# A change to a kernel

A Trainium2 kernel in raw Bass. Each change is traced through the code before it is run; then its result is given, and at the end why.

## The inputs

From the reference program:

~~~python
kernel_name = 'mk_xattn_ffn_d2_seqx_r8_5f6793'
~~~

The reference program's inputs, by name, type and shape:

~~~text
x: float32 [2, 256, 512]
ctx_4096: float32 [2, 512, 512]
mask_BxSxS2_ff0: float32 [2, 256, 512]
L0_xattn_x1_scale: float32 [1]
L0_xattn_x1_zp: float32 [1]
L0_xattn_x2_scale: float32 [1]
L0_xattn_x2_zp: float32 [1]
L0_ffn_w_gate: float32 [1376, 512]
L0_ffn_w_up: float32 [1376, 512]
L0_ffn_w_down: float32 [512, 1376]
L1_xattn_wq: float32 [512, 4096]
L1_xattn_wk: float32 [512, 1024]
L1_xattn_wv: float32 [512, 1024]
L1_xattn_wo: float32 [4096, 512]
L1_ffn_gate_w: float32 [1376, 512]
L1_ffn_up_w: float32 [1376, 512]
L1_ffn_down_w: float32 [512, 1376]
L1_ffn_gate_scale: float32 []
L1_ffn_up_scale: float32 []
L1_ffn_down_scale: float32 []
~~~

## The kernel

This version passes the check below. Parts that the changes do not touch are left out, as marked.

~~~python
from contextlib import ExitStack
import numpy as np
import concourse.bass as bass
from concourse import mybir
ALU = mybir.AluOpType
ACT = mybir.ActivationFunctionType
AX = mybir.AxisListType
F32 = mybir.dt.float32
F32R = mybir.dt.float32r
BF16 = mybir.dt.bfloat16
FP8 = mybir.dt.float8e4
U32 = mybir.dt.uint32
U16 = mybir.dt.uint16
I32 = mybir.dt.int32
P = 128
BATCH, SEQ, D, CTX = 2, 256, 512, 512
TOK = BATCH * SEQ
NT = TOK // P
KD = D // P
CTOK = BATCH * CTX
NCT = CTOK // P
NH, NKV, DH = 32, 8, 128
INTER = 1376
# ... lines 24 to 29 stand in the diff
NCH = NFULL + 1
CH = MXT * D
ROW_BANKS = [4, 5, 0, 7]
HALF_BANK = (0, 4)
STEPS = (
# ... lines 35 to 39 left out
    ([("v", 5, 1), ("k", 4, 0)], [("k", 4, 1)]),
    ([("v", 6, 0), ("v", 6, 1)], [("v", 7, 0)]),
# ... lines 42 to 48 stand in the diff
EXP_MASK = 0x7F800000
ROUND = 1.5 * 2.0 ** 23
LIFT = 2.0 ** 22
FLOOR = 1.5 * 2.0 ** 20
# ... lines 53 to 58 stand in the diff
NUNIT = NH * BATCH // 2
NTILE = 4
# ... lines 61 to 67 left out
def after(eng, sem, value):
    if isinstance(value, int) and value <= 0:
        return
    eng.wait_ge(sem, value)
def first_keys(g):
    return isinstance(g, int) and g == 0
def within(index, count):
    return not isinstance(index, int) or 0 <= index < count
def build(nc, x, ctx_rows, ctx_cols, mask, scalars, ident, rope_k, rope_q, mxw, mxw_last,
          wk, wv, wq, wo, gate_w, up_w, down_w, k_scr, v_scr, out):
    with ExitStack() as ctx:
        def sem(name):
            return ctx.enter_context(nc.semaphore(name))
        def sb(name, shape, dt, scope=ctx):
            return scope.enter_context(nc.sbuf_tensor(name, shape, dt))
        ps = ctx.enter_context(nc.psum_tensor("ps", [P, 8 * 512], F32))
        psb = ps[:].bitcast(BF16)
        def bank(n, cols=512):
# ... lines 86 to 90 left out
        def bank16(n, cols):
            return psb[:, n * 1024:n * 1024 + cols]
# ... lines 93 to 96 left out
        idb = sb("idb", [P, P], BF16)
# ... lines 98 to 105 left out
        with ExitStack() as a:
# ... lines 107 to 110 left out
            v_st = sb("v_st", [P, NSLOT, 512], F32, a)
            mx_raw = sb("mx_raw", [P, NRAW, CH], F32, a)
# ... lines 113 to 119 stand in the diff
            q1 = sb("q1", [P, NT, D], BF16, a)
            q1T = sb("q1T", [P, NT, KD, P], BF16, a)
# ... lines 122 to 124 left out
            f6_e = sb("f6_e", [P, 2, 64], F32, a)
# ... lines 126 to 129 left out
            with ExitStack() as b:
                silu0 = sb("silu0", [P, 2, 512], F32, b)
                int0 = sb("int0", [P, IPAD], F32, b)
                f6 = sb("f6", [P, NT * D], FP8, b)
                f6c = sb("f6c", [P, NT * D], BF16, b)
                int_q = sb("int_q", [P, 2, IPAD], BF16, b)
                int_T = sb("int_T", [P, 2, IPAD], BF16, b)
# ... lines 137 to 177 left out
        mx_in = [sem(f"mx_in{i}") for i in range(NRAW)]
# ... lines 179 to 187 left out
        l0_sums, l0_read = sem("l0_sums"), sem("l0_read")
        l0_factors, l0_shared, l0_added = sem("l0_factors"), sem("l0_shared"), sem("l0_added")
        mx_peak, mx_expo = sem("mx_peak"), sem("mx_expo")
        mx_lifted, mx_added = sem("mx_lifted"), sem("mx_added")
        mx_scale, mx_scaled, mx_rounded = sem("mx_scale"), sem("mx_scaled"), sem("mx_rounded")
        mx_free = sem("mx_free")
        mx_ready = sem("mx_ready")
# ... lines 195 to 202 left out
        intq_ready, intq_turned, intT_ready = sem("intq_ready"), sem("intq_turned"), sem("intT_ready")
        down_sums, ffn0_done = sem("down_sums"), sem("ffn0_done")
        xh_turned, xth_ready, xtl_ready = sem("xh_turned"), sem("xth_ready"), sem("xtl_ready")
# ... lines 206 to 233 left out
        def keys_out(i, b):
            return k_copied, 2 * i + b + 1
# ... lines 236 to 246 left out
        def _(sp):
            def mx_load(i):
                after(sp, mx_free, 2 * (i - NRAW + 1))
                if i == NFULL:
                    sp.dma_start(mx_raw[:, i % NRAW, 0:D], mxw_last).then_inc(mx_in[i % NRAW], 16)
# ... lines 252 to 277 left out
            def chunk_turn(i):
                n = 1 if i == NFULL else MXT
                sp.wait_ge(mx_ready, 2 * NFULL + 1 if i == NFULL else 2 * i + 2)
# ... lines 281 to 395 left out
            for i, b in LATE_KEYS[:4]:
                key_store(i, b)
# ... lines 398 to 404 stand in the diff
            with sp.Fori(1, NKV - 1) as g:
                for u in range(4):
                    unit(4 * g + u, u, g)
            for c in range(2):
                for m, w in enumerate((gate_w, up_w, down_w)):
# ... lines 410 to 412 left out
            def ffn_load(c, p):
                if within(c, NI):
                    after(sp, fw_split, 2 * c - 2)
                    for m, w in enumerate((gate_w, up_w, down_w)):
                        sp.dma_start(ffn_raw[:, p, m], w[bass.ds(c, 1)].rearrange("o p c -> (o p) c")).then_inc(fw_in[p], 16)
            with sp.Fori(0, (NI - 3) // 2) as it:
                for j in range(2):
                    ffn_load(2 * it + 2 + j, j)
            ffn_load(NI - 1, (NI - 1) % 2)
# ... lines 422 to 426 left out
        def _(pe):
# ... lines 428 to 433 left out
            def attention0(b):
                if b == 0:
                    pe.wait_ge(consts_ready, 2)
                    pe.wait_ge(q1T_in, 16)
                pe.wait_ge(q2_ready, b + 1)
                n = take(("l", b, 0))
                for k in range(KD):
                    last = mm(bank(n), ones[:], q2[:, 4 * b + k], start=(k == 0), stop=(k == KD - 1))
                last.then_inc(l0_sums, 1)
                for t in range(2):
                    n = take(("l", b, t + 1))
                    for k in range(KD):
                        last = mm(bank(n), q1T[:, 2 * b + t, k], q2[:, 4 * b + k], start=(k == 0), stop=(k == KD - 1))
                    last.then_inc(l0_sums, 1)
            def key_part(i, b, n, parts):
                for k in parts:
                    last = mm(bank(n), wk_sb[:, i % 2, k], ctxT[:, k, b * CTX:(b + 1) * CTX], start=(k == 0), stop=(k == KD - 1))
                if parts[-1] == KD - 1:
                    last.then_inc(k_sums, 1)
# ... lines 453 to 456 left out
            def first_values():
                units = STEPS[0][0]
                for k in range(KD):
                    pe.wait_ge(ctxT0_in[k], 16)
                    pe.wait_ge(wv0_in[k], 16)
                    for unit in units:
                        i = unit[1]
                        last = mm(bank(rotating(unit)), ctxT[:, k, i * P:(i + 1) * P], wv_sb[:, k, 0:512], start=(k == 0), stop=(k == KD - 1))
                        if k == KD - 1:
                            last.then_inc(v_sums, 1)
# ... lines 467 to 471 left out
            def values(i, h, n):
                if (i, h) == (0, 1):
                    pe.wait_ge(wv1_in, 16)
                for k in range(KD):
                    last = mm(bank(n), ctxT[:, k, i * P:(i + 1) * P], wv_sb[:, k, h * 512:(h + 1) * 512], start=(k == 0), stop=(k == KD - 1))
                last.then_inc(v_sums, 1)
# ... lines 478 to 494 left out
            def gate_up_slice(t, c):
                lo, hi = slices[c]
                n = 3 * t + c
                if n == 0:
                    for i in range(2 * NI // MXT + 1):
                        pe.wait_ge(WT_in[i], 16)
                    pe.wait_ge(*keys_out(5, 0))
# ... lines 502 to 505 left out
                w = (hi - lo) * P
                for m in range(2):
                    for k in range(KD):
                        last = mm(bank(4 + 2 * (n % 2) + m, w).rearrange("p (t c) -> p t c", c=P), q1T[:, t, k],
                                  WT[:, m * NI + lo:m * NI + hi, k * P:(k + 1) * P], start=(k == 0), stop=(k == KD - 1))
                last.then_inc(gu_sums, 1)
# ... lines 512 to 521 stand in the diff
                i, b = LATE_KEYS[n]
                if parts[0] == 0:
                    pe.wait_ge(wk_in[i % 2], 16 * (i // 2 + 1))
                    if n == 0:
                        pe.wait_ge(mx_free, 2 * NFULL)
                    if n == 1:
                        pe.wait_ge(inter_ready, 3 * NT)
# ... lines 529 to 537 stand in the diff
                if t == 0:
                    for i in range(2 * NI // MXT + 1, NCH):
                        pe.wait_ge(WT_in[i], 16)
                if t == 1:
# ... lines 542 to 547 stand in the diff
            gate_up(0)
            gate_up(1)
            gate_up_slice(2, 0)
            late_keys(0, range(2, 4))
# ... lines 552 to 554 left out
            turn_inter(0)
            gate_up(3)
            turn_inter(1)
            down(0)
            down(1)
# ... lines 560 to 574 stand in the diff
                        if t == NT - 1:
                            last.then_inc(xh_turned, 1)
            def three(out_ap, left, right, first, final):
                mm(out_ap, left[0], right[0], start=first, stop=False)
# ... lines 579 to 586 stand in the diff
                b, n, pair, hh = u % 2, 4 * U + j, (u // 2) % 2, j // 2
                if u < 2 and j == 0:
# ... lines 589 to 592 left out
                if isinstance(U, int) and n == 1:
                    pe.wait_ge(*keys_out(*LATE_KEYS[3]))
                cols = slice(b * SEQ + (j % 2) * P, b * SEQ + (j % 2) * P + P)
                three(bank(j % 2), [qt[:, pair, hh, s, cols] for s in range(2)], [kt[:, s, b] for s in range(2)],
                      True, True).then_inc(scores, 1)
            def turn_probs(U, u, j):
                V, v, i = (U, u, j - 3) if j == 3 else (U - 1, (u - 1) % 4, j + 1)
                if not within(V, NUNIT):
                    return
# ... lines 602 to 609 stand in the diff
            def weigh(U, u, j, g):
                V, v, k = (U - 1, (u - 1) % 4, 0) if j == 3 else (U - 2, (u - 2) % 4, j + 1)
                if not within(V, NUNIT):
                    return
                b = v % 2
# ... lines 615 to 620 stand in the diff
                             k == 0, k == 3)
                if k == 3:
                    last.then_inc(pv_sums, 1)
            def query(U, u, j):
# ... lines 625 to 627 left out
                if j == 1:
                    pe.wait_ge(wq_split, H + 1)
                    after(pe, q_cosed, H - 1 if isinstance(H, int) and H <= 4 else H)
                steps = [(k, l, r) for k in range(KD) for l, r in ((0, 0), (0, 1), (1, 0))]
                for n in range(4 * j - 4, 4 * j):
                    k, l, r = steps[n]
                    if isinstance(H, int) and H == 0 and n == 0:
                        pe.wait_ge(*keys_out(*LATE_KEYS[1]))
                    if isinstance(H, int) and H == 0 and (l, r) == (0, 0):
                        pe.wait_ge(xtl_ready, k + 1)
                    last = mm(query_bank(H), wq_sb[:, par, l, k], xt[:, r, k], start=(n == 0), stop=(n == 11))
                if j == 3:
                    last.then_inc(q_sums, 1)
            def project(U, u, j):
# ... lines 642 to 649 left out
                if hh == 0:
                    after(pe, proj_added, 2 * V)
                    if not isinstance(V, int) or V < NUNIT - 2:
                        after(pe, proj_added, 2 * V + i)
                last = three(project_bank(V, i), [oT[:, v % 2, s, hh * SEQ + i * P:hh * SEQ + (i + 1) * P] for s in range(2)],
                             [wo_sb[:, pair, hh, s] for s in range(2)], hh == 0, hh == 1)
                if hh == 1:
                    last.then_inc(proj_sums, 1)
            def unit(U, u, g):
                for j in range(4):
                    if j % 2 == 1:
                        project(U, u, j)
                    score(U, u, j, g)
# ... lines 663 to 670 stand in the diff
                unit(U, U % 4, U // 4)
            with pe.Fori(1, NKV - 1) as g:
# ... lines 673 to 683 left out
            def turn_batch(b):
                pe.wait_ge(ln_ready, 3 * NT + 2 * b + 2)
                for k in range(KD):
                    for t in range(2):
                        lo = (k % 2) * SEQ + t * P
                        last = nc.tensor.transpose(bank(HALF_BANK[b] + k // 2)[:, lo:lo + P],
                                                   xhat[:, 2 * b + t, k * P:(k + 1) * P], idf[:])
                    if k % 2 == 1:
                        last.then_inc(xh_turned, 1)
            def gate_up1_batch(c, b, parts):
                pe.wait_ge(fw_split, 2 * c + 1)
                cols = slice(b * SEQ, (b + 1) * SEQ)
                for m, ks in parts:
                    done = (g1_sums, u1_sums)[m]
                    for k in ks:
                        if c == 0 and m == 0:
                            pe.wait_ge(xtl_ready, KD + 2 * b + k // 2 + 1)
                        last = three(bank(2 * m + c)[:, cols], [fw[c][:, m, s, k * P:(k + 1) * P] for s in range(2)],
                                     [xt_again[:, s, k, cols] for s in range(2)], k == 0, k == KD - 1)
                    if b == 1 and ks[-1] == KD - 1:
                        last.then_inc(done, 1)
            def gate_up1(c, p):
                pe.wait_ge(fw_split, 2 * c + 1)
                after(pe, int1_ready, c - 1)
                for m, done in ((0, g1_sums), (1, u1_sums)):
                    for k in range(KD):
                        last = three(bank(2 * m + p), [fw[p][:, m, s, k * P:(k + 1) * P] for s in range(2)],
                                     [xt_again[:, s, k] for s in range(2)], k == 0, k == KD - 1)
                    last.then_inc(done, 1)
            def down1(c, p):
                pe.wait_ge(fw_split, 2 * c + 2)
                pe.wait_ge(int1_split, c + 1)
                for t in range(NT):
                    last = three(bank(4 + t), [int1s[:, p, s, t * P:(t + 1) * P] for s in range(2)],
                                 [fw[p][:, 2, s] for s in range(2)], isinstance(c, int) and c == 0, isinstance(c, int) and c == NI - 1)
                    last.then_inc(d1_sums, 1)
# ... lines 720 to 739 left out
        def _(act):
            copy = nc.scalar.copy
# ... lines 742 to 745 left out
            def copy_keys(i, b):
                act.wait_ge(k_sums, 2 * i + b + 1)
                seq = 2 * i + b
                slot = seq % NSLOT
                after(act, k_stored[slot], 16 * (seq // NSLOT))
                copy(k_st[:, slot], bank(key_bank(i, b))).then_inc(k_copied, 1)
            def copy_values(i, h):
# ... lines 753 to 756 left out
                copy(v_st[:, slot], bank(rotating(("v", i, h)))).then_inc(v_copied, 1)
            def mx_lift(i, h):
# ... lines 759 to 761 left out
                lo = LIFT_BANK[h] * 512
                nc.scalar.activation(ps[:, lo:lo + n], mx_raw[:, i % NRAW, h * HALF:h * HALF + n], ACT.Abs, scale=LIFT).then_inc(mx_lifted, 1)
# ... lines 764 to 784 left out
            def share(b):
                act.wait_ge(l0_factors, 3)
                act.wait_ge(l0_sums, 3 * b + 1)
                for t in range(2 * b, 2 * b + 2):
                    nc.scalar.activation(xhat[:, t], bank(rotating(("l", b, 0))), ACT.Identity, bias=rs1[:, 1, t:t + 1],
                                         scale=l0_scale[:, 0:1]).then_inc(l0_shared, 1)
# ... lines 791 to 805 left out
            copy(idb[:], idf[:]).then_inc(consts_ready, 1)
            copy_keys(0, 0)
            rows_keep()
            copy_keys(0, 1)
# ... lines 810 to 814 left out
            copy_keys(1, 0)
            context_round(0)
            copy_keys(1, 1)
# ... lines 818 to 822 left out
            copy_keys(2, 0)
            context_keep(0)
            mx_lift(4, 0)
# ... lines 826 to 833 stand in the diff
            copy_values(4, 1)
            share(1)
            copy_keys(3, 0)
            mx_lift(6, 0)
            copy_keys(3, 1)
# ... lines 839 to 841 left out
            copy_keys(4, 0)
            mx_lift(7, 0)
            mx_lift(7, 1)
            copy_keys(4, 1)
# ... lines 846 to 850 left out
            copy_keys(5, 0)
# ... lines 852 to 855 left out
                after(act, inter_ready, n - 1)
                nc.scalar.activation(silu0[:, n % 2, 0:w], bank(4 + 2 * (n % 2), w), ACT.Silu).then_inc(silu_ready, 1)
# ... lines 858 to 867 stand in the diff
            silu(0)
            silu(1)
            silu_slice0(2, 0)
            copy_keys(*LATE_KEYS[0])
            silu_slice0(2, 1)
            silu_slice0(2, 2)
            keep_inter(0)
# ... lines 875 to 891 stand in the diff
                n = 4 * U + j
                act.wait_ge(rowmax, n + 1)
# ... lines 894 to 897 left out
            def probs_high(U, u, j):
# ... lines 899 to 905 left out
                copy(pT[:, v % 2, 0, :, i * P:(i + 1) * P], bank(2 + i % 2).rearrange("p (k c) -> p k c", k=4)).then_inc(ph_ready, 1)
            def unit(U, u, g):
                for j in range(4):
                    if j == 0 and within(U + 2, NH):
                        H = U + 2
                        act.wait_ge(q_sums, H + 1)
                        after(act, q_roped, H)
                        copy(q_swp[0:64], query_bank(H)[64:128])
# ... lines 914 to 920 stand in the diff
                        act.wait_ge(pv_sums, V + 1)
                        after(act, proj_sums, 2 * V - 2)
                        copy(oT[:, u % 2, 0], bank(4 + u % 2)).then_inc(oh_ready, 1)
                    probs_high(U, u, j)
                    exponent(U, u, j)
                    if j == 2 and within(U + 2, NH):
# ... lines 927 to 929 left out
                        copy(qt[:, par // 2, par % 2, 0], q_cos[:]).then_inc(qh_ready, 1)
                    if j == 1 and u == 3 and not first_keys(g + 1) and within(g + 1, NKV):
                        act.wait_ge(key_roped, 2 * g + 3)
                        after(act, scores, 4 * U)
                        copy(kt[:, 0, 0], kr[:, 0]).then_inc(kh_ready, 1)
                    if j == 1 and u == 0 and not first_keys(g) and within(g, NKV):
                        act.wait_ge(key_roped, 2 * g + 2)
                        after(act, scores, 4 * U)
                        copy(kt[:, 0, 1], kr[:, 1]).then_inc(kh_ready, 1)
                    if j == 3 and u < 2 and within(g, NKV):
                        act.wait_ge(vr_in[u], 16 * (g + 1))
                        after(act, pv_sums, U - 1)
                        copy(vt[:, 0, u], vr[:, u]).then_inc(vh_ready, 1)
# ... lines 943 to 953 left out
            def inter_high(c, p):
                act.wait_ge(int1_ready, c + 1)
                after(act, u1_sums, c + 1)
                copy(int1s[:, p, 0], int1[:, p]).then_inc(int1h_ready, 1)
            for b in range(BATCH):
                for n in range(2):
                    act.wait_ge(xh_turned, KD + 2 * b + n + 1)
                    copy(xt_again[:, 0, 2 * n:2 * n + 2, b * SEQ:(b + 1) * SEQ],
# ... lines 962 to 964 left out
            with act.Fori(1, (NI + 1) // 2) as it:
# ... lines 966 to 970 left out
        def _(pool):
            tt, ts = nc.gpsimd.tensor_tensor, nc.gpsimd.tensor_scalar
            blocks = lambda ap: ap.rearrange("p (n b) -> p n b", b=BLK)
            over = lambda ap, n: ap.unsqueeze(2).to_broadcast([P, n, BLK])
            nc.gpsimd.memset(ones[:], 1.0).then_inc(consts_ready, 1)
            def width(i):
                return D if i == NFULL else CH
            def halves(i):
                return [slice(0, D)] if i == NFULL else [slice(h * HALF, (h + 1) * HALF) for h in range(2)]
# ... lines 980 to 986 stand in the diff
                    tt(blocks(mx_raw[:, p, cols]), blocks(mx_raw[:, p, cols]), over(mx_r[:, p, lo:lo + n], n), ALU.mult).then_inc(mx_scaled, 1)
            def scale_out(i):
# ... lines 989 to 995 stand in the diff
            def rows_out(h):
                pool.wait_ge(f6_clipped, 1)
# ... lines 998 to 1006 stand in the diff
                tt(kr_swp[:, b], kr_swp[:, b], ropeK[:, 1], ALU.mult).then_inc(key_sined, 1)
# ... lines 1008 to 1021 stand in the diff
                    rows_out(1)
# ... lines 1023 to 1026 left out
            def split(high, low, raw, h_done, l_done, count):
                pool.sem_inc(pool_past_wait, 1)
                nc.gpsimd.tensor_scalar(high, raw, 1.0, 1.0, ALU.mult, ALU.mult).then_inc(h_done, 1)
                pool.wait_ge(h_done, count)
# ... lines 1031 to 1037 stand in the diff
            def query_split(U, u, g):
                H, par = U + 4, u % 2
# ... lines 1040 to 1043 left out
            def unit(U, u, g):
                for j in range(4):
                    V, v, i = (U, u, j - 1) if j else (U - 1, (u - 1) % 4, 3)
                    if within(V, NUNIT):
                        pool.wait_ge(inverse, 4 * V + i + 1)
                        pool.sem_inc(pool_past_wait, 1)
                        nc.gpsimd.tensor_scalar(prob[:, i], prob[:, i], rinv[:, i:i + 1], 1.0, ALU.mult, ALU.mult).then_inc(probs, 1)
                    if isinstance(U, int) and U in (-2, -1) and j == 0:
                        query_split(U, u, g)
                    if j == 0 and within(U + 2, NH):
                        pool.wait_ge(q_swapped, U + 3)
                        tt(q_swp[:].rearrange("p (b c) -> p b c", b=BATCH), q_swp[:].rearrange("p (b c) -> p b c", b=BATCH),
                           ropeQ[:, 1].unsqueeze(1).to_broadcast([P, BATCH, SEQ]), ALU.mult).then_inc(q_sined, 1)
# ... lines 1057 to 1060 left out
                    if j == 3 and u in (1, 2) and within(g + 1, NKV) and not first_keys(g + 1):
                        b = u - 1
                        pool.wait_ge(kr_in[b], 48 * g + 96)
                        tt(kr[:, b], kr[:, b], ropeK[:, 0], ALU.mult).then_inc(key_cosed, 1)
                        tt(kr_swp[:, b], kr_swp[:, b], ropeK[:, 1], ALU.mult).then_inc(key_sined, 1)
# ... lines 1066 to 1077 left out
            def split_early(U, j):
# ... lines 1079 to 1087 left out
                nc.gpsimd.tensor_scalar(fw[c][:, m, 0], ffn_raw[:, c, m], 1.0, 1.0, ALU.mult, ALU.mult).then_inc(fwh_ready, 1)
# ... lines 1089 to 1100 left out
            def split_gate_up(c, p, turn, behind=0):
                pool.wait_ge(fw_in[p], 48 * (turn + 1))
                after(pool, u1_sums, c - 1)
                pool.sem_inc(pool_past_wait, 1)
                for m in range(2):
                    nc.gpsimd.tensor_scalar(fw[p][:, m, 0], ffn_raw[:, p, m], 1.0, 1.0, ALU.mult, ALU.mult).then_inc(fwh_ready, 1)
                pool.wait_ge(fwh_ready, 3 * c + 2)
                after(pool, int1_split, behind)
                tt(fw[p][:, 0:2, 1], ffn_raw[:, p, 0:2], fw[p][:, 0:2, 0].bitcast(F32), ALU.subtract).then_inc(fw_split, 1)
            def split_down(c, p):
                after(pool, d1_sums, NT * (c - 1))
                pool.sem_inc(pool_past_wait, 1)
                nc.gpsimd.tensor_scalar(fw[p][:, 2, 0], ffn_raw[:, p, 2], 1.0, 1.0, ALU.mult, ALU.mult).then_inc(fwh_ready, 1)
                pool.wait_ge(fwh_ready, 3 * c + 3)
                tt(fw[p][:, 2, 1], ffn_raw[:, p, 2], fw[p][:, 2, 0].bitcast(F32), ALU.subtract).then_inc(fw_split, 1)
# ... lines 1116 to 1126 left out
        def _(dve):
            tt, ts, stt = nc.vector.tensor_tensor, nc.vector.tensor_scalar, nc.vector.scalar_tensor_tensor
            blocks = lambda ap: ap.rearrange("p (n b) -> p n b", b=BLK)
            over = lambda ap, n: ap.unsqueeze(2).to_broadcast([P, n, BLK])
# ... lines 1131 to 1143 left out
            def standardise(lo, hi, between=None):
# ... lines 1145 to 1159 left out
                for t in range(lo, hi):
                    ts(xhat[:, t], X[:, t], meanvar[:, t, 0:1], rstd[:, t:t + 1], ALU.subtract, ALU.mult).then_inc(ln_ready, 1)
# ... lines 1162 to 1169 left out
            def quantise_rows():
# ... lines 1171 to 1176 left out
                scal.mark(ts(sx[:, 5:6], sx[:, 3:4], float(D), None, ALU.mult))
                scal.mark(nc.vector.memset(sx[:, 6:7], ROUND))
                chain(scal, nc.vector.memset(sx[:, 7:8], -(ROUND + 128.0)))
                tt(l0_scale[:, 0:1], sx[:, 2:3], sx[:, 4:5], ALU.mult).then_inc(l0_factors, 1)
                tt(l0_scale[:, 1:2], sx[:, 2:3], sx[:, 5:6], ALU.mult).then_inc(l0_factors, 1)
                layernorm(True)
            def clip_rows():
                dve.wait_ge(q1_rounded, 1)
                ts(rows(xhat[:]), rows(xhat[:]), ROUND, ROUND + 255.0, ALU.max, ALU.min).then_inc(q1_clipped, 1)
            def clip_context(b):
                dve.wait_ge(q2_rounded, b + 1)
                rows_b = rows(ctx_f[:, 4 * b:4 * b + 4])
                ts(rows_b, rows_b, ROUND, ROUND + 255.0, ALU.max, ALU.min).then_inc(q2_clipped, 1)
            def sum_rows():
                dve.wait_ge(q1_ready, NT)
                chain(quant, ts(rs1[:, 1], rs1[:, 0], sx[:, 3:4], None, ALU.mult))
                dve.wait_ge(l0_factors, 2)
                ts(rs1[:, 1], rs1[:, 1], l0_scale[:, 1:2], sx[:, 4:5], ALU.add, ALU.mult).then_inc(l0_factors, 1)
# ... lines 1195 to 1201 stand in the diff
            def mx_peaks(i):
                p, n = i % NRAW, width(i)
                dve.wait_ge(mx_in[p], 16 * (i // NRAW + 1))
# ... lines 1205 to 1212 stand in the diff
                p, n = i % 2, D if i == NFULL else HALF
                v = mx_raw[:, i % NRAW, h * HALF:h * HALF + n]
                lo = LIFT_BANK[h] * 1024
                lifted = psb[:, lo:lo + 2 * n].rearrange("p (n h) -> p n h", h=2)[:, :, 1]
                dve.wait_ge(mx_lifted, 2 * i + h + 1)
                stt(v, lifted, FLOOR, v, ALU.max, ALU.add).then_inc(mx_added, 1)
                dve.wait_ge(mx_added, 2 * i + h + 1)
                after(dve, mx_ready, 2 * (i - 1))
                stt(mx_q[:, p, h * HALF:h * HALF + n], lifted, FLOOR, v, ALU.max, ALU.subtract).then_inc(mx_free, 1)
            def mx_clip(i):
                p, n = i % 2, width(i)
                dve.wait_ge(mx_free, 2 * i + (1 if i == NFULL else 2))
                ts(mx_q[:, p, 0:n], mx_q[:, p, 0:n], 1.5, -1.5, ALU.min, ALU.max).then_inc(mx_rounded, 1)
            def fp6(src, n, turn):
                m = n // BLK
                chain(f6s, nc.vector.tensor_reduce(f6_amax[:, 0:m], blocks(src), AX.X, ALU.max, apply_absolute_value=True))
                fp6_scale(src, n, turn)
            def fp6_scale(src, n, turn):
                m = n // BLK
                e = f6_e[:, turn % 2, 0:m]
                chain(f6s, ts(f6_amax[:, 0:m].bitcast(U32), f6_amax[:, 0:m].bitcast(U32), EXP_MASK, None, ALU.bitwise_and))
                chain(f6s, ts(e, f6_amax[:, 0:m], 2.0 ** -100, 2.0 ** 4, ALU.max, ALU.mult))
                chain(f6s, ts(f6_r[:, 0:m].bitcast(I32), e.bitcast(I32), -1.0, float(0x7F000000), ALU.mult, ALU.add))
                chain(f6s, tt(blocks(f6[:, 0:n]), blocks(src), over(f6_r[:, 0:m], m), ALU.mult, saturate=False))
            def fp6_clip(n, earlier):
                for s, count in earlier:
                    after(dve, s, count)
                ts(f6c[:, 0:n], f6[:, 0:n], 7.5 / 64, -7.5 / 64, ALU.min, ALU.max).then_inc(f6_clipped, 1)
# ... lines 1241 to 1245 left out
            for i in range(NFULL):
                if i != L0_AT + 2:
                    mx_round(i, 0)
# ... lines 1249 to 1256 stand in the diff
                    sum_rows()
                    clip_context(0)
                if i == 3:
                    clip_context(1)
                if i == NFULL - 1:
                    mx_round(NFULL, 0)
# ... lines 1263 to 1272 stand in the diff
                    fp6_clip(NT * D, [])
            mx_clip(NFULL)
            bounds = [(0, 512), (512, 1024), (1024, IPAD)]
            def inter(t):
                return int0[:] if t % 2 == 0 else rows(xhat[:])[:, 0:IPAD]
            def inter_product(t, c):
                if t == NT:
                    return
                n, (lo, hi) = 3 * t + c, bounds[c]
                dve.wait_ge(silu_ready, n + 1)
                tt(inter(t)[:, lo:hi], silu0[:, n % 2, 0:hi - lo], bank(5 + 2 * (n % 2), hi - lo), ALU.mult).then_inc(inter_ready, 1)
            def inter_quantise(t):
                m = IPAD // BLK
                dve.wait_ge(inter_ready, 3 * t + 3)
                chain(f6s, nc.vector.tensor_reduce(f6_amax[:, 0:m], blocks(inter(t)), AX.X, ALU.max, apply_absolute_value=True))
                inter_product(t + 1, 0)
                inter_product(t + 1, 1)
                fp6_scale(inter(t), IPAD, t + 1)
                inter_product(t + 1, 2)
                fp6_clip(IPAD, [(q1_ready, NT + 2), (intq_ready, t)])
            def add_down(t):
                dve.wait_ge(down_sums, t + 1)
                tt(X[:, t], bank(2 + t % 2), X[:, t], ALU.add).then_inc(ffn0_done, 1)
            def first_key_add(b):
                dve.wait_ge(key_cosed, b + 1)
                dve.wait_ge(key_sined, b + 1)
                tt(kr[:, b], kr[:, b], kr_swp[:, b], ALU.add).then_inc(key_roped, 1)
            def first_key_low(b):
                dve.wait_ge(kh_ready, b + 1)
                tt(kt[:, 1, b], kr[:, b], kt[:, 0, b].bitcast(F32), ALU.subtract).then_inc(k_split, 1)
# ... lines 1303 to 1312 left out
            dve.wait_ge(ffn0_done, NT - 1)
# ... lines 1314 to 1317 left out
            dve.wait_ge(ffn0_done, NT)
            row_stats(NT - 1)
            normalise(NT - 1, NT)
            def rows_low():
                for k in range(KD):
                    dve.wait_ge(xth_ready, k + 1)
                    tt(xt[:, 1, k], bank(ROW_BANKS[k]), xt[:, 0, k].bitcast(F32), ALU.subtract).then_inc(xtl_ready, 1)
            def rows_low_again(b):
                cols = slice(b * SEQ, (b + 1) * SEQ)
                for n in range(2):
                    dve.wait_ge(xth_ready, KD + 2 * b + n + 1)
                    tt(xt_again[:, 1, 2 * n:2 * n + 2, cols], bank(HALF_BANK[b] + n).rearrange("p (k c) -> p k c", k=2),
                       xt_again[:, 0, 2 * n:2 * n + 2, cols].bitcast(F32), ALU.subtract).then_inc(xtl_ready, 1)
# ... lines 1331 to 1334 left out
            def unit(U, u, g):
                for j in range(4):
                    if j % 2 == 1 and within(U - 3, NUNIT):
# ... lines 1338 to 1340 left out
                        tt(X[:, tile], project_bank(V, i), X[:, tile], ALU.add).then_inc(proj_added, 1)
                    if j == 3 and within(U - 2, NUNIT):
                        dve.wait_ge(oh_ready, U - 1)
                        tt(oT[:, u % 2, 1], bank(4 + u % 2), oT[:, u % 2, 0].bitcast(F32), ALU.subtract).then_inc(o_split, 1)
# ... lines 1345 to 1355 left out
                    if j == 0 and within(U + 2, NH):
                        H = U + 2
# ... lines 1358 to 1361 left out
                        tt(q_cos[:].rearrange("p (b c) -> p b c", b=BATCH), query_bank(H).rearrange("p (b c) -> p b c", b=BATCH),
                           ropeQ[:, 0].unsqueeze(1).to_broadcast([P, BATCH, SEQ]), ALU.mult).then_inc(q_cosed, 1)
# ... lines 1364 to 1370 left out
                    if j == 1 and within(U + 2, NH):
                        dve.wait_ge(q_sined, U + 3)
                        dve.wait_ge(q_cosed, U + 3)
                        tt(q_cos[:], q_cos[:], q_swp[:], ALU.add).then_inc(q_roped, 1)
                    if j == 2 and within(U + 2, NH):
                        par = (u + 2) % 4
                        dve.wait_ge(qh_ready, U + 3)
                        tt(qt[:, par // 2, par % 2, 1], q_cos[:], qt[:, par // 2, par % 2, 0].bitcast(F32), ALU.subtract).then_inc(q_split, 1)
                    if j == 2 and u in (3, 0) and not first_keys(g + 1 if u == 3 else g) and within(g + 1 if u == 3 else g, NKV):
                        b = 0 if u == 3 else 1
                        dve.wait_ge(kh_ready, 2 * (g + 1) + 1 if u == 3 else 2 * g + 2)
                        tt(kt[:, 1, b], kr[:, b], kt[:, 0, b].bitcast(F32), ALU.subtract).then_inc(k_split, 1)
                    if (u, j) in ((2, 2), (3, 0)) and within(g + 1, NKV) and not first_keys(g + 1):
# ... lines 1384 to 1386 left out
                        tt(kr[:, b], kr[:, b], kr_swp[:, b], ALU.add).then_inc(key_roped, 1)
                    if j == 0 and u in (1, 2) and within(g, NKV):
                        b = u - 1
                        dve.wait_ge(vh_ready, 2 * g + b + 1)
                        tt(vt[:, 1, b], vr[:, b], vt[:, 0, b].bitcast(F32), ALU.subtract).then_inc(v_split, 1)
# ... lines 1392 to 1398 left out
            def add_projection(V, i):
                dve.wait_ge(proj_sums, 2 * V + i + 1)
                tile = 2 * (V % 2) + i
                tt(X[:, tile], project_bank(V, i), X[:, tile], ALU.add).then_inc(proj_added, 1)
# ... lines 1403 to 1490 left out
~~~

## The check

Each version is built for the chip and then run in the instruction-level simulator with its race detector on. The run must end, and the outputs must be finite and agree with the reference within bounds. A version can fail by a data race, a semaphore race, a deadlock, NaN or inf, wrong values, a read of memory that it has not written, or a refusal by the build. The simulator fills memory that was never written with NaN and refuses most reads of bytes that still belong to an earlier tile.

## Change 1, to the kernel above

~~~diff
--- before.py
+++ after.py
@@ -24,6 +24,7 @@
 NI = -(-INTER // P)
 IPAD = NI * P
 BLK = 32
+LAST_PARTS = ((0, 6 * P), (6 * P, IPAD))
 NMX = 3 * NI
 MXT = 4
 NFULL = NMX // MXT
@@ -42,7 +43,8 @@
     ([("v", 7, 1), ("k", 5, 0)], []),
 )
 LATE_KEYS = ((5, 1), (6, 0), (6, 1), (7, 0), (7, 1))
-LATE_BANK = (3, 6, 2, 1, 3)
+LATE_BANK = (3, 6, 2, 1, 5)
+LAST_KEY_AT = {(0, 1): range(0, 2), (0, 3): range(2, 3), (1, 1): range(3, 4)}
 VALUES = [unit[1:] for step in STEPS for part in step for unit in part if unit[0] == "v"]
 KEYS_AT = {1: 2, 2: 3, 4: 4, 5: 5}
 L0_AT = 4
@@ -53,6 +55,7 @@
 HALF = 2 * D
 NSLOT = 4
 NRAW = 3
+NEXP = 4
 ROTATE = (4, 5, 6, 7)
 LIFT_BANK = (0, 2)
 WARM = 8
@@ -113,7 +116,7 @@
             mx_w = sb("mx_w", [P, 2, CH], BF16, a)
             mx_q = sb("mx_q", [P, 2, CH], BF16, a)
             mx_amax = sb("mx_amax", [P, CH // BLK], F32, a)
-            mx_e = sb("mx_e", [P, NRAW, CH // BLK], F32, a)
+            mx_e = sb("mx_e", [P, NEXP, CH // BLK], F32, a)
             mx_r = sb("mx_r", [P, NRAW, CH // BLK], F32, a)
             sb("pad", [P, 64], F32, a)
             WT = sb("WT", [P, NMX, D], BF16, a)
@@ -398,7 +401,7 @@
             sp.wait_ge(ffn0_done, NT)
             for U in range(4):
                 unit(U, U, 0)
-                if U == 0:
+                if U == 2:
                     key_store(*LATE_KEYS[4])
             for slot in range(NSLOT):
                 sp.wait_ge(k_stored[slot], 16 * (2 * NKV // NSLOT))
@@ -512,10 +515,10 @@
             def gate_up(t):
                 for c in range(len(slices)):
                     gate_up_slice(t, c)
-            def turn_inter(t):
-                pe.wait_ge(intq_ready, t + 1)
+            def turn_inter(t, part=0, cols=range(NI)):
+                pe.wait_ge(intq_ready, t + part + 1)
                 after(pe, intT_ready, t)
-                for c in range(NI):
+                for c in cols:
                     last = nc.tensor.transpose(bank16(0, IPAD)[:, c * P:(c + 1) * P], int_q[:, t % 2, c * P:(c + 1) * P], idb[:])
                 last.then_inc(intq_turned, 1)
             def late_keys(n, parts):
@@ -529,9 +532,9 @@
                     if n == 2:
                         pe.wait_ge(ffn0_done, 3)
                     if n == 3:
-                        pe.wait_ge(intT_ready, NT)
+                        pe.wait_ge(intT_ready, NT + 1)
                     if n == 4:
-                        pe.wait_ge(ffn0_done, 4)
+                        pe.wait_ge(xtl_ready, 2)
                 key_part(i, b, LATE_BANK[n], parts)
             def down(t):
                 pe.wait_ge(intT_ready, t + 1)
@@ -542,6 +545,8 @@
                     pe.wait_ge(*keys_out(*LATE_KEYS[0]))
                 after(pe, ffn0_done, t - 1)
                 for c in range(NI):
+                    if t == NT - 1 and c == LAST_PARTS[1][0] // P:
+                        pe.wait_ge(intT_ready, NT + 1)
                     last = mm(bank(2 + t % 2), int_T[:, t % 2, c * P:(c + 1) * P], WT[:, 2 * NI + c], start=(c == 0), stop=(c == NI - 1))
                 last.then_inc(down_sums, 1)
             late_keys(0, range(0, 2))
@@ -560,15 +565,17 @@
             turn_inter(2)
             late_keys(1, range(0, 2))
             down(NT - 2)
-            late_keys(1, range(2, 4))
-            turn_inter(NT - 1)
-            late_keys(2, range(0, 1))
+            split_at = LAST_PARTS[1][0] // P
+            turn_inter(NT - 1, 0, range(split_at))
+            late_keys(1, range(2, 3))
+            turn_inter(NT - 1, 1, range(split_at, NI))
             down(NT - 1)
-            late_keys(2, range(1, 4))
+            late_keys(1, range(3, 4))
+            late_keys(2, range(0, 2))
             def turn_rows():
                 for t in range(NT):
                     if t == NT - 1:
-                        late_keys(3, range(0, 2))
+                        late_keys(2, range(2, 3))
                     pe.wait_ge(ln_ready, 2 * NT + t + 1)
                     for k in range(KD):
                         last = nc.tensor.transpose(bank(ROW_BANKS[k])[:, t * P:(t + 1) * P], xhat[:, t, k * P:(k + 1) * P], idf[:])
@@ -579,8 +586,8 @@
                 mm(out_ap, left[0], right[1], start=False, stop=False)
                 return mm(out_ap, left[1], right[0], start=False, stop=final)
             turn_rows()
-            late_keys(3, range(2, 4))
-            late_keys(4, range(0, 1))
+            late_keys(2, range(3, 4))
+            late_keys(3, range(0, 2))
             def score(U, u, j, g):
                 if not within(U, NUNIT):
                     return
@@ -602,8 +609,8 @@
                 n = 4 * V + i
                 pe.wait_ge(probs, n + 1)
                 after(pe, p_split, n - 1)
-                if isinstance(V, int) and n < 2:
-                    pe.wait_ge(*keys_out(*LATE_KEYS[2 + 2 * n]))
+                if isinstance(V, int) and n == 0:
+                    pe.wait_ge(*keys_out(*LATE_KEYS[2]))
                 for k in range(4):
                     last = nc.tensor.transpose(bank(2 + i % 2)[:, k * P:(k + 1) * P], prob[:, i, k * P:(k + 1) * P], idf[:])
                 last.then_inc(p_turned, 1)
@@ -615,6 +622,8 @@
                 if k == 0:
                     pe.wait_ge(p_split, 4 * V + 4)
                     after(pe, o_split, V - 1)
+                    if isinstance(V, int) and V == 1:
+                        pe.wait_ge(*keys_out(*LATE_KEYS[4]))
                     if v < 2:
                         pe.wait_ge(v_split, 2 * (g if u > 0 else g - 1) + b + 1)
                 last = three(bank(4 + v % 2), [vt[:, s, b, k] for s in range(2)], [pT[:, v % 2, s, k] for s in range(2)],
@@ -663,8 +672,10 @@
                     turn_probs(U, u, j)
                     weigh(U, u, j, g)
                     query(U, u, j)
-                    if isinstance(U, int) and U == -1 and j == 3:
-                        late_keys(4, range(1, 4))
+                    if isinstance(U, int) and U == -2 and j == 3:
+                        late_keys(3, range(2, 4))
+                    if isinstance(U, int) and (U, j) in LAST_KEY_AT:
+                        late_keys(4, LAST_KEY_AT[U, j])
                     if j % 2 == 0:
                         project(U, u, j)
             for U in range(-3, 4):
@@ -826,8 +837,8 @@
             mx_lift(4, 1)
             copy_values(3, 1)
             copy_keys(2, 1)
+            share(0)
             context_keep(1)
-            share(0)
             copy_values(4, 0)
             mx_lift(5, 0)
             mx_lift(5, 1)
@@ -858,10 +869,10 @@
             def silu(t):
                 for c in range(len(widths)):
                     silu_slice0(t, c)
-            def keep_inter(t):
-                act.wait_ge(intq_turned, t + 1)
+            def keep_inter(t, part=0, lo=0, hi=IPAD):
+                act.wait_ge(intq_turned, t + part + 1)
                 after(act, down_sums, t - 1)
-                copy(int_T[:, t % 2], bank16(0, IPAD)).then_inc(intT_ready, 1)
+                copy(int_T[:, t % 2, lo:hi], bank16(0, IPAD)[:, lo:hi]).then_inc(intT_ready, 1)
             def first_key_high(b):
                 act.wait_ge(key_roped, b + 1)
                 copy(kt[:, 0, b], kr[:, b]).then_inc(kh_ready, 1)
@@ -875,17 +886,17 @@
             silu(3)
             keep_inter(1)
             keep_inter(2)
+            for part, (lo, hi) in enumerate(LAST_PARTS):
+                keep_inter(NT - 1, part, lo, hi)
             copy_keys(*LATE_KEYS[1])
-            keep_inter(NT - 1)
             first_key_high(0)
-            copy_keys(*LATE_KEYS[2])
             def rows_high():
                 for k in range(KD):
                     act.wait_ge(xh_turned, k + 1)
                     copy(xt[:, 0, k], bank(ROW_BANKS[k])).then_inc(xth_ready, 1)
             nc.scalar.activation(rsum[:, 0:1], sc[:, 0:1], ACT.Exp, scale=0.0)
             rows_high()
-            copy_keys(*LATE_KEYS[3])
+            copy_keys(*LATE_KEYS[2])
             def exponent(U, u, j):
                 if not within(U, NUNIT):
                     return
@@ -914,7 +925,9 @@
                         copy(q_swp[64:128], query_bank(H)[0:64]).then_inc(q_swapped, 1)
                         if isinstance(U, int) and H == 0:
                             first_key_high(1)
-                        if isinstance(U, int) and U == 0:
+                        if isinstance(U, int) and U == -1:
+                            copy_keys(*LATE_KEYS[3])
+                        if isinstance(U, int) and U == 2:
                             copy_keys(*LATE_KEYS[4])
                     if j == 3 and within(U - 2, NUNIT):
                         V = U - 2
@@ -980,7 +993,7 @@
             def scale_in(i):
                 m, p = width(i) // BLK, i % NRAW
                 pool.wait_ge(mx_expo, i + 1)
-                ts(mx_r[:, p, 0:m].bitcast(I32), mx_e[:, p, 0:m].bitcast(I32), -1.0, -(2.0 ** 24), ALU.mult, ALU.add).then_inc(mx_scale, 1)
+                ts(mx_r[:, p, 0:m].bitcast(I32), mx_e[:, i % NEXP, 0:m].bitcast(I32), -1.0, -(2.0 ** 24), ALU.mult, ALU.add).then_inc(mx_scale, 1)
                 pool.wait_ge(mx_scale, i + 1)
                 for cols in halves(i):
                     n, lo = (cols.stop - cols.start) // BLK, cols.start // BLK
@@ -989,7 +1002,7 @@
                 pool.wait_ge(mx_rounded, i + 1)
                 if i >= 2:
                     pool.wait_ge(WT_in[i - 2], 16)
-                p, e = i % 2, i % NRAW
+                p, e = i % 2, i % NEXP
                 for cols in halves(i):
                     n, lo = (cols.stop - cols.start) // BLK, cols.start // BLK
                     tt(blocks(mx_w[:, p, cols]), blocks(mx_q[:, p, cols]), over(mx_e[:, e, lo:lo + n], n), ALU.mult).then_inc(mx_ready, 1)
@@ -998,9 +1011,11 @@
                 n = HALF // BLK
                 tt(blocks(q1[:, 2 * h:2 * h + 2].rearrange("p t d -> p (t d)")), blocks(f6c[:, h * HALF:(h + 1) * HALF]),
                    over(f6_e[:, 0, h * n:(h + 1) * n], n), ALU.mult).then_inc(q1_ready, 1)
-            def fp6_out(dst, n, turn, done):
+            def fp6_out(dst, turn, done, parts):
                 pool.wait_ge(f6_clipped, turn + 1)
-                tt(blocks(dst), blocks(f6c[:, 0:n]), over(f6_e[:, turn % 2, 0:n // BLK], n // BLK), ALU.mult).then_inc(done, 1)
+                for lo, hi in parts:
+                    n = (hi - lo) // BLK
+                    tt(blocks(dst[:, lo:hi]), blocks(f6c[:, lo:hi]), over(f6_e[:, turn % 2, lo // BLK:hi // BLK], n), ALU.mult).then_inc(done, 1)
             def first_key_rotate(b):
                 pool.wait_ge(kr_in[b], 48)
                 tt(kr[:, b], kr[:, b], ropeK[:, 0], ALU.mult).then_inc(key_cosed, 1)
@@ -1008,14 +1023,15 @@
             def rows_add(b):
                 for t in range(2 * b, 2 * b + 2):
                     pool.wait_ge(l0_shared, t + 1)
+                    pool.wait_ge(l0_read, t + 1)
                     tt(X[:, t], X[:, t], xhat[:, t], ALU.add).then_inc(l0_added, 1)
             scale_in(0)
             scale_in(1)
             for i in range(NFULL):
+                if i in (L0_AT, L0_AT + 1):
+                    rows_add(i - L0_AT)
                 if i + 2 <= NFULL:
                     scale_in(i + 2)
-                if i in (L0_AT - 1, L0_AT):
-                    rows_add(i - L0_AT + 1)
                 scale_out(i)
                 if i == L0_AT + 1:
                     rows_out(0)
@@ -1031,7 +1047,7 @@
                 tt(low, raw, high.bitcast(F32), ALU.subtract).then_inc(l_done, 1)
             for t in range(NT):
                 after(pool, intq_turned, t - 1)
-                fp6_out(int_q[:, t % 2], IPAD, t + 1, intq_ready)
+                fp6_out(int_q[:, t % 2], t + 1, intq_ready, LAST_PARTS if t == NT - 1 else [(0, IPAD)])
             pool.wait_ge(wq_in[0], 16)
             pool.wait_ge(ln_ready, 3 * NT - 1)
             split(wq_sb[:, 0, 0], wq_sb[:, 0, 1], wq_raw[:, 0], wqh_ready, wq_split, 1)
@@ -1195,7 +1211,6 @@
             def attention0(b):
                 for t in range(2 * b, 2 * b + 2):
                     dve.wait_ge(l0_sums, 2 * b + t % 2 + b + 2)
-                    dve.wait_ge(l0_added, t + 1)
                     stt(X[:, t], bank(rotating(("l", b, t % 2 + 1))), sx[:, 4:5], X[:, t], ALU.mult, ALU.add).then_inc(l0_read, 1)
             def width(i):
                 return D if i == NFULL else CH
@@ -1205,8 +1220,8 @@
                 after(dve, mx_expo, i)
                 nc.vector.tensor_reduce(mx_amax[:, 0:n // BLK], blocks(mx_raw[:, p, 0:n]), AX.X, ALU.max, apply_absolute_value=True).then_inc(mx_peak, 1)
             def mx_exponents(i):
-                p, m = i % NRAW, width(i) // BLK
-                after(dve, mx_ready, 2 * (i - NRAW + 1))
+                p, m = i % NEXP, width(i) // BLK
+                after(dve, mx_ready, 2 * (i - NEXP + 1))
                 dve.wait_ge(mx_peak, i + 1)
                 ts(mx_e[:, p, 0:m].bitcast(U32), mx_amax[:, 0:m].bitcast(U32), EXP_MASK, 0x80000000, ALU.bitwise_and, ALU.bitwise_or).then_inc(mx_expo, 1)
             def mx_round(i, h):
@@ -1249,8 +1264,6 @@
                     mx_round(i, 1)
                 if i + 2 <= NFULL:
                     mx_peaks(i + 2)
-                if i in (L0_AT, L0_AT + 1):
-                    attention0(i - L0_AT)
                 if i == 0:
                     clip_rows()
                 if i == 2:
@@ -1263,10 +1276,12 @@
                 mx_clip(i)
                 if i + 2 <= NFULL:
                     mx_exponents(i + 2)
+                if i in (L0_AT - 1, L0_AT):
+                    attention0(i - L0_AT + 1)
                 if i == L0_AT + 1:
                     mx_round(i + 1, 0)
                     mx_round(i + 1, 1)
-                    dve.wait_ge(l0_read, NT)
+                    dve.wait_ge(l0_added, NT)
                     layernorm(False)
                     dve.wait_ge(ln_ready, 2 * NT)
                     fp6(rows(xhat[:]), NT * D, 0)
~~~

### Trace

1. Hunks in order.
- `LAST_PARTS`: columns (0,768) and (768,1408), with NI = 11.
- `LATE_BANK[4]` goes from 3 to 5; `LAST_KEY_AT` is new.
- `mx_e` grows to `NEXP = 4` slots.
- SP: the store of key (7,1) moves from U == 0 to U == 2.
- PE `turn_inter` gains `part` and `cols` (`intq_ready`, `intq_turned`, `bank16(0, IPAD)`).
- PE `late_keys`: n == 3 waits `intT_ready` NT+1; n == 4 waits `xtl_ready` 2.
- PE `down(3)` gains a wait at c == 6; the late keys are reordered around `turn_rows`.
- PE `turn_probs` drops the wait for key 4; `weigh` gains it at V == 1; late keys 3 and 4 move into `unit`.
- ACT: `share(0)` moves before `context_keep(1)`; `keep_inter` is split; the key copies move later.
- POOL: `mx_e` index; `fp6_out` in parts; `rows_add` waits `l0_read` and moves one trip later.
- DVE: `attention0` loses its `l0_added` wait and moves earlier; `mx_exponents` uses NEXP; `layernorm(False)` waits `l0_added`.

2. Semaphore counts for t = 3. `intq_ready` reaches 4 after part 0 and 5 after part 1; `turn_inter` waits 4 and 5. `intq_turned` likewise reaches 4 and 5, and `keep_inter` waits `t + part + 1` = 4 and 5. `intT_ready` reaches 4 and 5; `down(3)` waits 4, then 5 before c = 6. Waits for t < 3 keep their meaning. The counts agree.

3. Banks of the split. `bank16(0, IPAD)` is `psb[:, 0:1408]` in bf16, and one 2 KiB bank holds 1024 bf16 elements.
- Part 0: columns 0..767, bytes 0..1535, all in bank 0.
- Part 1: columns 768..1407, bytes 1536..2815. c = 6 and c = 7 cover bytes 1536..2047, still bank 0; c = 8..10 are in bank 1.

The split at 6·P is not on the bank boundary, which is 8·P. All 128 partitions are written and read.

4. Who touches bank 0 after part 0? ACT runs `act.wait_ge(intq_turned, t + part + 1)` = 4, then `after(act, down_sums, 2)`, then `copy(int_T[:, 1, 0:768], bank16(0, IPAD)[:, 0:768])`, which raises `intT_ready` to 4.

PE, after its part 0, runs `late_keys(1, range(2, 3))`. There `parts[0]` is 2, so the guarded waits are skipped and one matmul goes to bank 6. Then `turn_inter(3, 1, range(6, 11))` waits `intq_ready >= 5` and `after(pe, intT_ready, t)` with t = 3.

Is the ACT read of bank 0 ordered against the PE transposes c = 6, 7 into bank 0? `intT_ready >= 3` was already met by `keep_inter(2)`; the wait has no `part` term. `intq_ready >= 5` comes from POOL's second `tt`, which follows only `f6_clipped` and `intq_turned >= 2`, with nothing from ACT's part-0 copy. In the other direction ACT waits for 4, not 5. The first PE wait on `intT_ready >= 4` is in `down(3)`, issued after the part-1 transposes.

The Trainium skill, "PSUM — Partial Sum Buffer", states that two engines on one bank and quadrant at once collide even at disjoint columns, and that guarding goes by bank and quadrant, not by address. The TensorE write at bytes 1536..2047 and the ScalarE read at bytes 0..1535 are such a pair, and neither wait orders them. This is a PSUM bank conflict, and the overlap is the intended timing: POOL issues both parts back to back.

5. Part 1 copy against later PE writes. `down(3)` writes bank 3 while ACT reads banks 0 and 1, so they are disjoint. `turn_rows` writes bank 0 after `down(3)`, which has waited `intT_ready >= 5`. `late_keys(3, ...)` into bank 1 waits NT+1 = 5. Both are covered.

6. The layer-0 sum into `X`. The order is now DVE first, POOL second. `rows_add` waits `l0_shared >= t+1` and `l0_read >= t+1` before `tt(X[:, t], X[:, t], xhat[:, t], ALU.add)`. DVE waits `l0_added >= 4` before `layernorm(False)` reads `X` and rewrites `xhat`. The two additions commute up to rounding.

Cycle check: DVE runs `attention0(0)` at the end of i = 3, and POOL runs `rows_add(0)` at the start of i = 4, ahead of `scale_in(6)` and `scale_out(4)`. On ACT, `share(0)` needs `l0_factors >= 3` (DVE `sum_rows` at i = 2) and stands before `mx_lift(5, ·)`. `share(1)` stands after `mx_lift(5, ·)`, which needs `scale_in(5)` at POOL i = 3, and before `mx_lift(6, 0)`, which needs `scale_in(6)` at POOL i = 4. POOL's `rows_add(1)` at i = 5 then finds both inputs, and DVE's wait at i = 5 is met before it needs `scale_in(7)`. The position of PE's `attention0` in `STEPS` is left out. Among the printed lines no cycle forms.

7. `mx_e` with four slots. `mx_exponents(i)` writes slot i % 4 after `mx_ready >= 2(i−3)`: for i = 4 that is 2, meaning `scale_out(0)` is done; for i = 8 (NFULL = 33 // 4 = 8) it is 10, meaning `scale_out(4)` is done with slot 0. `scale_in` and `scale_out` both index `i % NEXP`. Growth is 64 × 4 = 256 bytes per partition; the total cannot be formed. Writer and readers match.

8. Late keys 1 and 2. Key 1 in bank 6 accumulates k = 0, 1, then 2, then 3, with only other banks written in between; `k_sums` still rises in the order 1, 2, 3, 4. ACT copies it after both `keep_inter` parts, which need only PE work issued earlier. Key 2 in bank 2 starts after `ffn0_done >= 3`, stops after `turn_rows`, and is copied after `rows_high`; `turn_probs` n == 0 waits for that copy before writing bank 2. These hold.

9. Key 3 in bank 1. It stops at U = −2, j = 3 and is copied at ACT's U = −1, j = 0. `score` at n == 1 waits `keys_out(*LATE_KEYS[3])` before writing `bank(1)`. The body of `query_bank` is left out, so its overlap with bank 1 is not judged.

10. Key 4 in bank 5. `ROW_BANKS[1] = 5`; `xtl_ready >= 2` follows DVE's read, which itself followed `xth_ready >= 2`. The group runs at (0,1), (0,3), (1,1). The first `weigh` into bank 5 is V = 1, k = 0 at U = 2, j = 3, and it waits for the copy at ACT's U = 2, j = 0. The dropped wait in `turn_probs` guarded bank 3, which key 4 no longer uses; `add_down(3)` precedes `ln_ready` for the last tile, which PE waits on in `turn_rows`. `project_bank` and `query_bank` are left out. SP's store now sits at U == 2, ahead of the final `k_stored` waits. No printed line breaks here.

11. Weighing. The one fault on the printed lines is step 4: the missing order between ACT's part-0 copy out of bank 0 and PE's transposes c = 6, 7 into bank 0. The order is absent on every schedule, and it comes before the attention loop where the unseen bank choices matter. The data columns are disjoint, so values would be unaffected in a checker that goes by bytes alone; a check that counts bank conflicts should report it. The forecast is a data race of the PSUM bank kind.

Verdict before the run: it fails with a data race (chance of passing: 14 in 100).

### Result

The version failed with a data race.

~~~text
PsumBankConflict: PSUM bank conflict (core 0): PE WRITE(ps) and the earlier Activation READ(ps) both use PSUM bank 0, partitions 0-31, and nothing orders them: the earlier instruction is Activation instruction #78 and engine PE is only synchronized with Activation instructions through #77.
Prior Instruction I-2551 : ACT TensorCopy wait:S[down_sums]>=2 out=[dt.bfloat16@int_T_set+1408:[[2816, 128], [1, 768]]] in=[dt.bfloat16@ps_set:[[8192, 128], [1, 768]]]  update:S[intT_ready]++1
Current Instruction I-841 :  PE Matmult wait:S[intT_ready]>=3 out=[dt.bfloat16@ps_set+768:[[8192, 128], [1, 128]]] in=[dt.bfloat16@idb_set:[[128, 128], [1, 128]], dt.bfloat16@int_q_set+2176:[[2816, 128], [1, 128]]] start_tensor_calc=True stop_tensor_calc=True is_transpose=True tile_size=(128, 128) tile_position=(0, 0) 
~~~

## Trying a fix

Step 4 found this fault: Activation instruction #78 is `keep_inter`'s part-0 copy of 768 columns, and PE's transpose at `ps_set+768` waits only for `intT_ready` 3. A repair must order the pair or separate their banks. Cutting `LAST_PARTS` at `8 * P` gives each part its own bank and keeps the overlap that a wait would remove.

~~~diff
--- before.py
+++ after.py
@@ -25,5 +25,5 @@
 IPAD = NI * P
 BLK = 32
-LAST_PARTS = ((0, 6 * P), (6 * P, IPAD))
+LAST_PARTS = ((0, 8 * P), (8 * P, IPAD))
 NMX = 3 * NI
 MXT = 4
~~~

Part 0 fills columns 0 to 1023, exactly bank 0; part 1 takes c = 8 to 10 in bank 1, whose last read `intT_ready` 3 already covers. The PE loops, the wait in `down(3)`, POOL's block ranges and ACT's copies all follow `LAST_PARTS`, and no count or buffer size changes. The remaining risk is a later fault that this one hid: the left-out `query_bank`, the moved keys 3 and 4, or a left-out wait that still takes `intq_ready` or `intT_ready` at NT as the end. Chance of passing: 77 in 100.

The patched version passed the check.

The run confirms that with the cut at `8 * P` nothing reports a bank conflict or a later fault in the simulator; the patched version was not run on a chip. The patch cures the fault without added order. It gives up part of the balance: part 0 grows from six transposes to eight. The cause's "waits only for `intT_ready` 3" is false: `pe.wait_ge(intq_ready, t + part + 1)` also waits for POOL's count of 5.

## Why change 1 failed

Before the change one copy followed all eleven transposes through `intq_turned`, and the next turn waited for that copy.

The rule comes from the Trainium skill, "PSUM — Partial Sum Buffer": two engines on one bank and quadrant collide even at disjoint columns. A chip would be harmed when the accesses overlap: error status 1004 and likely wrong data for the reader (not run).

The trace in hindsight. Step 4 decided it, on the byte ranges of step 3, and both hold. Step 1's "late keys 3 and 4 move into `unit`" is false in part: `late_keys(3, range(0, 2))` still stands before the loop, and k = 1 to 3 of key 4 were issued in `unit` before the change as well. The forecast did not rest on it. Step 6 rested on left-out lines for the place of PE's `attention0`, steps 9 and 10 on the unseen `query_bank` and `project_bank`, and step 7 formed no space total. The patched version moves only the split point, so its pass settles those doubts for the simulator: no deadlock, no refusal, no further race.

To carry over. When a PSUM staging region is split into parts so that TensorE fills one part while another engine drains the other, convert the split point to bytes with the view's dtype and check that the parts lie in different 2 KiB banks or different 32-partition quadrants, or that a wait orders the two accesses.
